# A change to a kernel

A Trainium2 kernel in raw Bass. Each change is traced through the code before it is run; then its result is given, and at the end why.

## The inputs

From the reference program:

~~~python
kernel_name = 'mk_xattn_ffn_d2_seqx_r4_407cd9'
~~~

The reference program's inputs, by name, type and shape:

~~~text
x: float32 [2, 1024, 256]
ctx_1024: float32 [2, 77, 256]
L0_xattn_w_q: float32 [256, 256]
L0_xattn_w_kv: float32 [256, 32]
L0_xattn_w_concat: float32 [256, 256]
L0_ffn_router_w: float32 [8, 256]
L0_ffn_gate_w: float32 [8, 1024, 256]
L0_ffn_up_w: float32 [8, 1024, 256]
L0_ffn_down_w: float32 [8, 256, 1024]
L1_xattn_Wq: float32 [256, 256]
L1_xattn_bq: float32 [256]
L1_xattn_Wk: float32 [256, 256]
L1_xattn_bk: float32 [256]
L1_xattn_Wv: float32 [256, 256]
L1_xattn_bv: float32 [256]
L1_ffn_gate_w: float32 [8, 256]
L1_ffn_w1: float32 [8, 256, 256]
L1_ffn_w2: float32 [8, 256, 256]
L1_ffn_w3: float32 [8, 256, 256]
L1_ffn_w1s: float32 [1, 256, 256]
L1_ffn_w2s: float32 [1, 256, 256]
L1_ffn_w3s: float32 [1, 256, 256]
~~~

## The kernel

This version passes the check below. Parts that the changes do not touch are left out, as marked.

~~~python
import numpy as np
import concourse.bass as bass
from concourse import mybir
from contextlib import ExitStack
P = 128
D = 256
KC = D // P
BATCH, SEQ, NKEY = 2, 1024, 77
NT = BATCH * SEQ // P
GT = 4
NG = NT // GT
GW = GT * P
HEADS, DH = 16, 16
HG = 3
HU = 6
UK = HU * DH
UM = UK + HU
UW = HU * NKEY
KD = 72
NW = -(-UW // P)
# ... lines 21 to 30 left out
E = 8
# ... lines 32 to 40 left out
SLOT = [SPAN[:t].count(2) if SPAN[t] == 2 else PAIRS + SPAN[:t].count(1) for t in range(T0)]
# ... lines 42 to 52 left out
EPS = 1e-5
class Count:
    def __init__(self, sem):
        self.sem, self.base, self.n, self.start = sem, 0, 0, 0
# ... lines 57 to 67 left out
def build_program(nc, A):
# ... lines 69 to 72 left out
    with ctx:
        sem = lambda name: ctx.enter_context(nc.semaphore(name))
# ... lines 75 to 79 left out
        def sb(name, shape, dt=f32, stack=ctx):
            return stack.enter_context(nc.sbuf_tensor(name, shape, dt))
        ident = sb("ident", [P, P])
# ... lines 83 to 90 left out
        ones = sb("ones", [P, P])
# ... lines 92 to 96 left out
        rowm = sb("rowm", [P, NW, HU])
        ctxT = sb("ctxT", [P, KC, BATCH * NKEY])
        wkv = sb("wkv", [P, KC, 2 * DH])
        rw = sb("rw", [P, 2, KC, E])
# ... lines 101 to 109 left out
        x_all = sb("x_all", [P, NT, D])
        lg = sb("lg", [P, NT, E])
        mhalf = sb("mhalf", [P, GT])
# ... lines 113 to 119 stand in the diff
        na = norm_set("a", sb("x_a", [P, GT, D]), sb("t_hi_a", [P, KC, GW], f32r), sb("t_lo_a", [P, KC, GW], f32r))
        nb = norm_set("b", xnb[:, 0:GT, :], tb_hi[:, 0, :, :], tb_hi[:, 1, :, :])
# ... lines 122 to 124 left out
        nm1 = sb("nm1", [P, 2, GT])
# ... lines 126 to 186 left out
        vraw = sb("vraw", [P, BATCH, NW, UM], f32, early)
# ... lines 188 to 213 left out
        ws_hi, ws_lo = shared_weights(w_hi), shared_weights(w_lo)
# ... lines 215 to 221 left out
        wsr = wr[:, 0:2, :].rearrange("p b n -> p (b n)")[:, 0:3 * KC * D].rearrange("p (w c n) -> p w c n", w=3, c=KC)
# ... lines 223 to 231 left out
            return wr[:, TOP * (g - 2) + c, :].rearrange("p (t d) -> p t d", d=D)
        ps = ctx.enter_context(nc.psum_tensor("ps", [P, 8, 512], f32))
# ... lines 234 to 249 stand in the diff
        def at(r, k):
            return FIRST_ROUTE[k] if r is r1 else 0
        ws_ok, ws_mm, mw_ok = sem("ws_ok"), sem("ws_mm"), sem("mw_ok")
        lt_mm, lt_cp, st_mm, x2d_ok = sem("lt_mm"), sem("lt_cp"), sem("st_mm"), sem("x2d_ok")
# ... lines 254 to 261 stand in the diff
            if n == 0:
                d.update({k: [sem(f"f{n}_{k}{p}") for p in range(2)] for k in ("x_in", "y_st")})
            return d
        f0, f1 = ffn_sems(0), ffn_sems(1)
        x1_in, y1_st = [sem(f"x1_in{k}") for k in range(XRING)], [sem(f"y1_st{k}") for k in range(RING)]
        w_in = [sem(f"w_in_{b}") for b in range(NB0)]
        xs_ok = sem("xs_ok")
        wd_hi, wd_lo = sem("wd_hi"), sem("wd_lo")
        nm_ok = sem("nm_ok")
        passed = sem("passed")
        block = ctx.enter_context(nc.Block())
        def mm(out, w, x, start, stop):
            return nc.tensor.matmul(out, w, x, start=start, stop=stop, skip_group_check=True)
# ... lines 275 to 311 left out
        def b_tile(a, n=E):
            return a.rearrange("p (t o) -> p t o", o=1).to_broadcast([P, a.shape[1], n])
# ... lines 314 to 351 left out
        def bank_of(kind, n):
            return POOLED[turns.index((kind, n)) % len(POOLED)]
# ... lines 354 to 383 left out
        def _(sp):
# ... lines 385 to 400 left out
            with sp.Fori(0, NG) as g:
                sp.wait_ge(nb["xn"], g + 1)
                sp.dma_start(rows(xn_d, g), nb["x"][:, :, :]).then_inc(xn_st, 16)
                sp.dma_start(rows(xn_d, g + NG), nb["x"][:, :, :]).then_inc(xn_st, 16)
# ... lines 405 to 417 left out
            sp.dma_start(wsr, A["ws"]).then_inc(ws_in, 16)
# ... lines 419 to 425 left out
            for g in range(NG):
                sp.wait_ge(xs_ok, TOP * g + 1)
                sp.dma_start(rows(xm_d, g), once[g][:, :, :]).then_inc(xn_st, 16)
                sp.wait_ge(xs_ok, TOP * g + 2)
                sp.dma_start(rows(xm_d, NG + g), xnb[:, g * GT:(g + 1) * GT, :]).then_inc(xn_st, 16)
# ... lines 431 to 444 left out
            for g in range(NG):
                sp.wait_ge(x5_ok, g + 1)
                sp.dma_start(rows(out_d, g), group(x_all, g)).then_inc(so_st, 16)
            for s, v in ((so_st, 16 * NG), (xn_st, 64 * NG)):
                sp.wait_ge(s, v)
        @block.gpsimd
        def _(pool):
            g = nc.gpsimd
            ch = Count(pool_ch)
            def link(ins):
                ins.then_inc(ch.sem, 1)
                pool.wait_ge(ch.sem, ch.up())
# ... lines 457 to 464 stand in the diff
            g.memset(mhalf[:, :], -0.5).then_inc(ident_ok, 1)
# ... lines 466 to 478 left out
            ins.then_inc(ctx_ok, 1)
# ... lines 480 to 488 left out
            pool.wait_ge(na["rstd"], 1)
            link(g.memset(q_lo[UK:UM, 0:HG, :].bitcast(f32), 0.0))
            g.memset(q_lo[P // 2:UK, HG - 1, :].bitcast(f32), 0.0).then_inc(const_ok, 1)
# ... lines 492 to 577 left out
            def add_experts(g):
# ... lines 579 to 581 left out
                nc.gpsimd.tensor_tensor(x2g, x2g, landed_last(g, 1), ALU.add).then_inc(x2_ok, 1)
            def root_of(n, k, gr):
                q = gr % 2
                pool.wait_ge(n["var"], NG + gr + 1)
                g.tensor_tensor(rs1[k][:, q, :], rs1[k][:, q, :], mhalf[:, :], ALU.pow).then_inc(n["rstd"], 1)
# ... lines 587 to 596 left out
            pool.wait_ge(xn_st, 64 * NG)
# ... lines 598 to 619 left out
        def _(act):
            s = nc.scalar
            def copy(o, i):
                return s.activation(o, i, ACT.Copy)
            def split_hi(n, k, b0, to=None):
                for c in range(KC):
                    act.wait_ge(n["mm"], KC * k + c + 1)
                    copy((to or n)["t_hi"][:, c, :], ps[:, b0 + c, :]).then_inc(n["hi"], 1)
# ... lines 628 to 634 stand in the diff
            def rows_hi(g):
                if g >= 1:
                    act.wait_ge(q_mm, KC * g)
                for c in range(KC):
                    act.wait_ge(na["mm"], KC * g + c + 1)
                    copy(na["t_hi"][:, c, :], ps[:, bank_of("x", KC * g + c + 1), :]).then_inc(na["hi"], 1)
            def queries_hi(u, piece=0):
# ... lines 642 to 644 left out
                copy(q_hi[to, slot_of(u), :], ps[rows_, bank_of("q", n), :]).then_inc(q_hs, 1)
            def sums(u):
# ... lines 647 to 650 left out
                copy(den[0:h, u % 2, :], ps[UK:UK + h, 3 + u % 2, :]).then_inc(dn_ok, 1)
            def shares(u):
# ... lines 653 to 656 left out
                copy(rb[0:k, u % 2, :], ps[0:k, bank_of("d", u + 1), :]).then_inc(rb_ok, 1)
            def outputs_hi(g, c):
# ... lines 659 to 661 left out
                copy(a_hi[:, g % 2, c, :], a32[:, c, :]).then_inc(a_hs, 1)
            def turned_hi(g):
                for c in range(KC):
                    act.wait_ge(nb["mm"], KC * g + c + 1)
                    copy(nb["t_hi"][:, c, :], ps[:, bank_of("y", KC * g + c + 1), :]).then_inc(nb["hi"], 1)
            def copy_logits(k, bank_):
                act.wait_ge(lt_mm, k + 1)
                copy(lgT[:, :], ps[0:E, bank_, :]).then_inc(lt_cp, 1)
            def exponents(r, k):
                act.wait_ge(r["sub"], at(r, "sub") + k + 1)
# ... lines 672 to 678 stand in the diff
            queries_hi(0)
            queries_hi(1, 0)
# ... lines 681 to 683 left out
            for b in range(SG * (NG + 2)):
# ... lines 685 to 704 left out
                    sums(HG * g)
                if st == 5 and g >= 2:
                    turned_hi(g - 2)
                if st == 7 and g >= 2:
                    copy_logits(g - 2, bank_of("l", g - 1))
                if st == 2 and g == NG + 1:
                    exponents(r0, 0)
                if b < NBLK:
                    w = width(UNIT[b], b - FIRST[UNIT[b]])
                    act.wait_ge(s_mm, b + 1)
                    if b >= 3:
                        act.wait_ge(p_ls, b - 2)
                    s.activation(p32[0:w, b % 3, :], ps[0:w, b % 2, :], ACT.Exp, scale=DH ** -0.5)
                    if b >= 4:
                        act.wait_ge(pv_mm, b - 3)
                    s.activation(p_hi[0:w, b % 4, :], ps[0:w, b % 2, :], ACT.Exp, scale=DH ** -0.5).then_inc(p_ex, 1)
                if st == 3 and 1 <= g <= NG:
                    outputs_hi(g - 1, 0)
                if st == 6 and 1 <= g <= NG:
                    outputs_hi(g - 1, 1)
# ... lines 725 to 739 stand in the diff
                copy(w_hi[:, b, :], wr[:, b, :]).then_inc(f0["w_hi"], 1)
            def x_hi0(t):
                n = SPAN[t] * P
                act.wait_ge(f0["xt_mm"], t + 1)
                copy(xe_hi[:, t % 2, :, 0:n], ps[:, 6 + t % 2, 0:KC * n].rearrange("p (c n) -> p c n", c=KC)
                     ).then_inc(f0["xt_hi"], 1)
            def y0(t):
# ... lines 747 to 750 left out
                for half in range(SPAN[t]):
                    act.wait_ge(f0["d_mm"], halves(t, half))
                    s.activation(ye[:, t % 2, half, :], ps[:, 4 + half, 0:D], ACT.Copy,
                                 scale=mw_t[:, SLOT[t]:SLOT[t] + 1]).then_inc(f0["y_ok"], 1)
            def pair0(t):
                after, more = t > 0 and SPAN[t - 1] == 1, t + 1 < T0
                for q in range(G0):
# ... lines 758 to 771 left out
                    copy(h_hi[:, q, :, :].rearrange("p c n -> p (c n)"), hf[:, q % 2, :]).then_inc(f0["h_hi"], 1)
# ... lines 773 to 799 left out
            def turned_h_hi(t, k):
                act.wait_ge(ht_mm, 2 * SPAN[:t].count(1) + k + 1)
                copy(h_hi[:, k, :, :].rearrange("p c n -> p (c n)"), ps[:, (5, 6 + t % 2)[k], :]).then_inc(f0["h_hi"], 1)
# ... lines 803 to 805 left out
                    x_hi0(0)
            for t in range(T0):
# ... lines 808 to 814 stand in the diff
                    act.wait_ge(st_mm, g)
                for c in range(KC):
                    act.wait_ge(na["mm"], KC * (NG + g) + c + 1)
                    copy(na["t_hi"][:, c, :], ps[:, 3 * (g % 2) + c, :]).then_inc(na["hi"], 1)
            def weigh(g):
# ... lines 820 to 823 left out
                for j in range(GT):
                    s.activation(p1[:, g % 2, j, 0:NKEY], p1[:, g % 2, j, 0:NKEY], ACT.Exp,
                                 bias=m1[:, g % 2, j:j + 1], accum_out=den1[:, g % 2, j:j + 1]
                                 ).then_inc(l_exp, 1)
            def turned_hi1(g):
# ... lines 829 to 831 left out
                copy(pt1_hi[:, :, :].rearrange("p c n -> p (c n)"), ps[0:NKEY, 3 * (g % 2) + 2, :]).then_inc(p1_hs, 1)
            def normed_rows(g):
                act.wait_ge(nm_ok, g + 1)
                for j in range(GT):
                    ins = s.activation(xnb[:, g * GT + j, :], x_all[:, g * GT + j, :], ACT.Identity, bias=nm1[:, g % 2, j:j + 1],
                                       scale=rs1["b"][:, g % 2, j:j + 1])
                ins.then_inc(nb["xn"], 1)
            def normed_hi(g):
                for c in range(KC):
                    act.wait_ge(nb["mm"], KC * (NG + g) + c + 1)
                    copy(tb_hi[:, g, c, :], ps[:, banks_turned(g) + c, :]).then_inc(nb["hi"], 1)
            def copy_logits1(g):
# ... lines 844 to 846 left out
                copy(lgT[:, :], ps[0:E, 6, :]).then_inc(lt_cp, 1)
            def gate_shared(g, i):
                act.wait_ge(sgu_mm, KC * g + i + 1)
                if g:
                    act.wait_ge(shf_ok, KC * (g - 1) + i + 1)
                s.activation(sgs[:, i, :], ps[:, bank_shared(g, i), :], ACT.Silu).then_inc(ss_ok, 1)
            def shared_hi(g):
                for i in range(KC):
                    act.wait_ge(shf_ok, KC * g + i + 1)
                    if g == NG - 1:
                        act.wait_ge(f1["d_mm"], T0)
                    elif g >= 1:
                        act.wait_ge(sd_mm, 2 * g)
                    copy(shared_part(h_hi, g)[:, i, :], hfs[:, i, :]).then_inc(sh_hi, 1)
# ... lines 861 to 910 left out
            def tile1(t):
# ... lines 912 to 918 left out
                if SPAN[t] == 2:
                    act.wait_ge(f1["h_mul"], t + 1)
                    copy(h_hi[:, p, :, :].rearrange("p c n -> p (c n)"), hf[:, p, :]).then_inc(f1["h_hi"], 1)
                else:
                    act.wait_ge(ht_mm, 2 * SINGLES + SPAN[:t].count(1) + 1)
                    copy(h_hi[:, p, :, 0:P], ps[:, 2 * p + 1, 0:2 * P].rearrange("p (c n) -> p c n", c=2)).then_inc(f1["h_hi"], 1)
# ... lines 925 to 949 left out
        def _(dve):
            v = nc.vector
            ch = Count(dve_ch)
            def link(ins):
                ins.then_inc(ch.sem, 1)
                dve.wait_ge(ch.sem, ch.up())
            def sub(o, a, b):
                return v.tensor_tensor(o, a, b, ALU.subtract)
            def statistics(n, src):
                alone(dve)
                for j in range(GT):
                    ins = v.bn_stats(n["st"][:, j, :], src(j))
                link(ins)
                alone(dve)
                for j in range(GT):
                    ins = v.bn_aggr(n["mv"][:, j, :], n["st"][:, j, :])
                ins.then_inc(n["var"], 1)
# ... lines 967 to 973 stand in the diff
                d = to or n
                for c in range(KC):
                    dve.wait_ge(n["hi"], KC * k + c + 1)
                    sub(d["t_lo"][:, c, :], ps[:, b0 + c, :], d["t_hi"][:, c, :]).then_inc(n["lo"], 1)
            def tile_of(g):
                return lambda j: x_all[:, ds(g * GT + j, 1), :].rearrange("p a d -> p (a d)")
            dve.wait_ge(c_in, 32)
            v.tensor_copy(wk_rep[:, :, :].rearrange("p c (h d) -> p c h d", d=DH),
                          wkv[:, :, 0:DH].rearrange("p c (o d) -> p c o d", o=1).to_broadcast([P, KC, HU, DH])
                          ).then_inc(wk_ok, 1)
# ... lines 984 to 995 stand in the diff
            dve.wait_ge(ws0_hi, 1)
# ... lines 997 to 1009 stand in the diff
            def rows_lo(g):
                for c in range(KC):
                    dve.wait_ge(na["hi"], KC * g + c + 1)
                    sub(na["t_lo"][:, c, :], ps[:, bank_of("x", KC * g + c + 1), :], na["t_hi"][:, c, :]
                        ).then_inc(na["lo"], 1)
            def queries_lo(u, piece=0):
                to, c, rows_ = PIECES[u % HG][piece]
                dve.wait_ge(q_hs, parts_done(u) - len(PIECES[u % HG]) + piece + 1)
                sub(q_lo[to, slot_of(u), :], ps[rows_, bank_of("q", KC * (u // HG) + c + 1), :], q_hi[to, slot_of(u), :]
# ... lines 1019 to 1027 left out
            def place_max(u):
                dve.wait_ge(mt_mm, u + 1)
                v.tensor_copy(q_hi[UK:UK + HEADS_OF[u], slot_of(u), :], ps[0:HEADS_OF[u], bank_of("t", u + 1), :]).then_inc(mt_ok, 1)
# ... lines 1031 to 1038 left out
            def outputs(u):
# ... lines 1040 to 1043 left out
                for of, c, to in PIECES[u % HG]:
                    v.tensor_tensor(a32[to, c, :], ps[of, 3 + u % 2, :], rb[of, u % 2, :], ALU.mult).then_inc(a_ok, 1)
            def residual(g, h):
                dve.wait_ge(cc_mm, 2 * g + h + 1)
                x2t = x_all[:, g * GT + 2 * h:g * GT + 2 * h + 2, :]
                v.tensor_tensor(x2t, ps[:, bank_of("c", 2 * g + h + 1), :].rearrange("p (t d) -> p t d", t=2), x2t, ALU.add
                                ).then_inc(x1_ok, 1)
            def turned_lo(g):
                for c in range(KC):
                    dve.wait_ge(nb["hi"], KC * g + c + 1)
                    sub(nb["t_lo"][:, c, :], ps[:, bank_of("y", KC * g + c + 1), :], nb["t_hi"][:, c, :]).then_inc(nb["lo"], 1)
            def exceed(r, k):
                ts = chosen(r, k)
                link(v.tensor_reduce(mx[:, ts], lg[:, ts, :], AX.X, ALU.max))
                sub(pr[:, ts, :], lg[:, ts, :], b_tile(mx[:, ts])).then_inc(r["sub"], 1)
            def choose_first(r, k):
                ts = chosen(r, k)
                dve.wait_ge(r["sub"], at(r, "sub") + k + 1)
# ... lines 1062 to 1064 left out
            def choose_second(r, k):
# ... lines 1066 to 1073 left out
                v.tensor_tensor(msk[:, ts, :], oh[:, 0, ts, :], oh[:, 1, ts, :], ALU.add).then_inc(r["msk"], 1)
            def scores_of(r, k):
                ts = chosen(r, k)
                link(v.tensor_reduce(top[:, 0, ts], ex[:, ts, :], AX.X, ALU.add))
                link(v.reciprocal(top[:, 0, ts], top[:, 0, ts]))
                v.tensor_tensor(top[:, 1, ts], top[:, 1, ts], top[:, 0, ts], ALU.mult).then_inc(r["top"], 1)
            def choose(r, k):
                choose_first(r, k)
                choose_second(r, k)
                if r is r1:
# ... lines 1084 to 1091 stand in the diff
            sub(k_lo[0:UK, :, :], kraw[:, :, :], k_hi[0:UK, :, :])
            block_lo(0)
# ... lines 1094 to 1102 left out
            dve.wait_ge(const_ok, 4)
            place_max(0)
# ... lines 1105 to 1110 stand in the diff
                g, st = divmod(b, SG)
                if st == 1 and 1 <= g <= NG:
# ... lines 1113 to 1151 left out
                if st == 0 and g >= 2:
                    residual(g - 2, 1)
# ... lines 1154 to 1165 stand in the diff
                if st == 8 and g >= 2 and g != NG:
                    keep_logits(g - 2)
                if st == 2 and g == NG + 1:
                    keep_logits(NG - 2)
                    dve.wait_ge(lg_ok, NG - 1)
                    exceed(r0, 0)
                    choose_first(r0, 0)
                if st == 6 and g == NG + 1:
                    choose_second(r0, 0)
                if b == 7:
                    dve.wait_ge(ws0_hi, 2)
                    sub(wc_lo[:, :, :], wraw2[:, :, :], wc_hi[:, :, :])
                    sub(rw_lo[:, :, :, :], rw[:, :, :, :], rw_hi[:, :, :, :]).then_inc(ws0_lo, 1)
                if b == NBLK + 4:
                    dve.wait_ge(l1_in, 96)
                    link(v.tensor_reduce(wq_mean[:, :], w1qT, AX.X, ALU.add))
                    link(v.tensor_scalar(wq_mean[:, :], wq_mean[:, :], 1.0 / D, None, ALU.mult))
# ... lines 1183 to 1189 stand in the diff
                if b == NBLK + 7:
                    for c in range(KC):
                        v.tensor_copy(g_lo[:, c, :, NKEY:KP], zpad[:, 0:BATCH].rearrange("p (b k) -> p b k", b=BATCH))
                        v.tensor_copy(g_hi[:, c, :, NKEY:KP], zpad[:, 0:BATCH].rearrange("p (b k) -> p b k", b=BATCH)
                                      ).then_inc(vg_lo, 1)
                    dve.wait_ge(vg_hi, 1)
                    sub(vp_lo[:, :, :], ps[0:NKEY, 1, :].rearrange("p (b n) -> p b n", b=BATCH), vp_hi[:, :, :]).then_inc(vg_lo, 1)
                    dve.wait_ge(vg_hi, 1 + KC)
                    for c in range(KC):
                        sub(g_lo[:, c, :, 0:NKEY], ps[:, 0, c * D:c * D + BATCH * NKEY].rearrange("p (b k) -> p b k", b=BATCH),
                            g_hi[:, c, :, 0:NKEY])
                    v.tensor_scalar(c0_b[:, :, :], ps[:, 0, :].rearrange("p (b n) -> p b n", b=BATCH)[:, :, BATCH * NKEY:(BATCH + 1) * NKEY],
                                    D ** -0.5, None, ALU.mult).then_inc(vg_lo, 1)
            def place(n, r):
# ... lines 1204 to 1243 left out
                v.tensor_scalar(eid[n][:, :], eid_f[0:1, :], -float(E - 1), None, ALU.add).then_inc(r["eid"], 1)
            def tables(n, r):
# ... lines 1246 to 1249 left out
                v.tensor_scalar(gat[n][:, 0:COLS], fnd[:, :], -1.0, 0.0, ALU.add, ALU.max).then_inc(r["tab"], 1)
                link(v.scalar_tensor_tensor(unused[:, :], fnd[:, :], 0.0, pad1[:, :], ALU.is_equal, ALU.mult))
                v.scalar_tensor_tensor(sca[n][:, 0:COLS], fnd[:, :], -1.0, unused[:, :], ALU.add, ALU.add).then_inc(r["tab"], 1)
            def sum_weights():
# ... lines 1254 to 1256 left out
                link(v.tensor_tensor(wts[:, 1, :], top[:, 1, :], wts[:, 0, :], ALU.mult))
                link(v.tensor_tensor(key[:, :, :], oh[:, 0, :, :], b_tile(wts[:, 0, :]), ALU.mult))
                link(v.tensor_tensor(tmp3[:, :, :], oh[:, 1, :, :], b_tile(wts[:, 1, :]), ALU.mult))
                link(v.tensor_tensor(key[:, :, :], key[:, :, :], tmp3[:, :, :], ALU.add))
                v.tensor_reduce(wsum[:, :], key[:, :, :].rearrange("p t e -> p e t"), AX.X, ALU.add).then_inc(ws_ok, 1)
            def mean_weights():
                dve.wait_ge(ws_mm, 1)
                link(v.tensor_scalar(d_e[:, :], n_e[:, :], 1.0, None, ALU.max))
                link(v.reciprocal(d_e[:, :], d_e[:, :]))
                link(v.tensor_tensor(mw_e[:, :], ps[:, 7, 0:E], d_e[:, :], ALU.mult))
# ... lines 1267 to 1272 stand in the diff
            place(0, r0)
            tables(0, r0)
            sum_weights()
            def w0_lo(t, b):
                dve.wait_ge(f0["w_hi"], parted(t, b))
                sub(w_lo[:, b, :], wr[:, b, :], w_hi[:, b, :]).then_inc(f0["w_lo"], 1)
            def x_lo0(t):
                n = SPAN[t] * P
                dve.wait_ge(f0["xt_hi"], t + 1)
                sub(xe_lo[:, t % 2, :, 0:n], ps[:, 6 + t % 2, 0:KC * n].rearrange("p (c n) -> p c n", c=KC),
# ... lines 1283 to 1287 left out
            def pair0(t):
                after = t > 0 and SPAN[t - 1] == 1
                for q in range(G0):
                    dve.wait_ge(f0["silu"], G0 * t + q + 1)
                    v.tensor_tensor(hf[:, q % 2, :], ps[:, 2 + q % 2, :], sg[:, q % 2, :], ALU.mult).then_inc(f0["h_mul"], 1)
# ... lines 1293 to 1314 left out
            def single0(t):
                on = t + 1 < T0
                for q in range(G0):
                    dve.wait_ge(f0["silu"], G0 * t + q + 1)
                    v.tensor_tensor(hf[:, q // 2, (q % 2) * FT:(q % 2 + 1) * FT], ps[:, (0, 2, 1, 3)[q], FT:2 * FT],
                                    sg[:, q // 2, (q % 2) * FT:(q % 2 + 1) * FT], ALU.mult).then_inc(f0["h_mul"], 1)
# ... lines 1321 to 1333 left out
                if b == 2:
                    x_lo0(0)
# ... lines 1336 to 1343 stand in the diff
                ins = v.tensor_tensor(x2g, x2g, landed_last(g, c), ALU.add)
# ... lines 1345 to 1349 left out
            def statistics1(n, k, g):
# ... lines 1351 to 1356 left out
                if g >= 2:
                    dve.wait_ge(n["rstd"], NG + g - 1)
                    if k == "b":
                        dve.wait_ge(n["xn"], NG + g - 1)
# ... lines 1361 to 1366 left out
                v.tensor_scalar(rs1[k][:, q, :], mv1[k][:, q, :, 1], EPS, None, ALU.add).then_inc(n["var"], 1)
            def shift_of(g):
                dve.wait_ge(nb["rstd"], NG + g + 1)
                v.scalar_tensor_tensor(nm1[:, g % 2, :], mv1["b"][:, g % 2, :, 0], -1.0, rs1["b"][:, g % 2, :], ALU.mult, ALU.mult
                                       ).then_inc(nm_ok, 1)
            def keyed_lo(g):
                for c in range(KC):
                    dve.wait_ge(na["hi"], KC * (NG + g) + c + 1)
                    sub(na["t_lo"][:, c, :], ps[:, 3 * (g % 2) + c, :], na["t_hi"][:, c, :]).then_inc(na["lo"], 1)
            def top_of1(g):
                q = g % 2
                dve.wait_ge(st_mm, g + 1)
                dve.wait_ge(na["rstd"], NG + g + 1)
# ... lines 1380 to 1391 left out
            def residual1(g):
                dve.wait_ge(l_exp, GT * (g + 1))
                link(v.reciprocal(den1[:, g % 2, :], den1[:, g % 2, :]))
                for j in range(GT):
                    dve.wait_ge(o1_mm, GT * g + 2 * (j // 2) + 2)
                    xt = x_all[:, g * GT + j, :]
                    v.scalar_tensor_tensor(xt, ps[:, 3 * (g % 2) + j // 2, (j % 2) * D:(j % 2 + 1) * D],
                                           den1[:, g % 2, j:j + 1], xt, ALU.mult, ALU.add).then_inc(x3_ok, 1)
# ... lines 1400 to 1518 left out
            dve.wait_ge(sgu_mm, KC)
# ... lines 1520 to 1525 left out
            dve.wait_ge(sgu_mm, KC * 2)
            for t in range(T0):
                tile1(t)
            def add_last(g):
# ... lines 1530 to 1532 left out
                v.tensor_tensor(x5g, x5g, landed_late(g, 1), ALU.add).then_inc(x5_ok, 1)
# ... lines 1534 to 1542 left out
            dve.wait_ge(so_ok, 2 * NG)
# ... lines 1544 to 1546 left out
        def _(pe):
            T = nc.tensor
            def transpose_group(n, k, b0):
                pe.wait_ge(n["xn"], k + 1)
                for c in range(KC):
                    for j in range(GT):
                        ins = T.transpose(ps[:, b0 + c, j * P:(j + 1) * P], n["x"][:, j, c * P:(c + 1) * P], ident[:, :])
                    ins.then_inc(n["mm"], 1)
            def w3(wh, wl, xh, xl, cols_w, cols_x):
                return [(wh[:, c, cols_w], wl[:, c, cols_w], xh[:, c, cols_x], xl[:, c, cols_x]) for c in range(KC)]
            pe.wait_ge(c_in, 32)
# ... lines 1558 to 1564 stand in the diff
                    at, w = (b * NW + j) * DH, min(P, UW - P * j)
# ... lines 1566 to 1572 stand in the diff
                for e in range(KC):
# ... lines 1574 to 1587 stand in the diff
                        mm(ps[:, 0, b * D + BATCH * NKEY:b * D + (BATCH + 1) * NKEY], bq_rep[:, e, :], kpT[:, e, b * NKEY:(b + 1) * NKEY],
                           e == 0, e == KC - 1)
# ... lines 1590 to 1596 stand in the diff
                    bank_free(pe, "x", KC * g + c + 1)
                    for j in range(GT):
                        ins = T.transpose(ps[:, bank_of("x", KC * g + c + 1), j * P:(j + 1) * P],
                                          na["x"][:, j, c * P:(c + 1) * P], ident[:, :])
                    ins.then_inc(na["mm"], 1)
            def queries(g, c):
# ... lines 1603 to 1605 left out
                mm3(ps[:, bank_of("q", n), :], w3(wq_hi, wq_lo, na["t_hi"], na["t_lo"], slice(c * P, (c + 1) * P), slice(0, GW))
                    ).then_inc(q_mm, 1)
            def rough_scores(u, j):
# ... lines 1609 to 1611 left out
                mm(ps[:, bank_of("m", GT * u + j + 1), 0:n], q_hi[0:UK, slot_of(u), j * P:(j + 1) * P],
                   k_hi[0:UK, batch_of(u // HG), 0:n], True, True).then_inc(mx_mm, 1)
# ... lines 1614 to 1633 left out
            def idle_products(k):
                for _ in range(k):
                    mm(ps[:, 4, :], wq_hi[:, 0, 0:P], wq_hi[:, 0:2, :].rearrange("p c d -> p (c d)"), True, True)
            def idle_products0(k):
                for _ in range(k):
                    mm(ps[:, 4, :], tb_hi[:, 0, 0, 0:P], tb_hi[:, 0, 0, :], True, True)
            def idle_products1(k):
                for _ in range(k):
                    mm(ps[:, 5, :], xe_hi[:, 0, 0, 0:P], xe_hi[:, 0, :, :].rearrange("p c n -> p (c n)"), True, True)
            def idle_products2(k, b):
# ... lines 1644 to 1655 stand in the diff
                    pe.wait_ge(ws0_lo, 2)
                pe.wait_ge(a_ls, KC * (g + 1))
                bank_free(pe, "c", 2 * g + half + 1)
                for j in range(2):
                    at = slice((2 * half + j) * P, (2 * half + j + 1) * P)
                    ins = mm3x(ps[:, bank_of("c", 2 * g + half + 1), j * D:(j + 1) * D],
# ... lines 1662 to 1676 left out
            def values(b):
# ... lines 1678 to 1681 left out
                pe.wait_ge(p_ls, b + 1)
                if j == 0 and bt and not batch_of((u - 1) // HG):
# ... lines 1684 to 1689 stand in the diff
                mm(out, v_hi[0:w, bt, j, :], p_lo[0:w, b % 4, :], False, last).then_inc(pv_mm, 1)
            block_rows(0)
            turn_rows(0)
            block_rows(1)
            pe.wait_ge(ws0_lo, 1)
            queries(0, 0)
            pe.wait_ge(kv_hi, 1)
            for j in range(GT):
                rough_scores(0, j)
            queries(0, 1)
# ... lines 1700 to 1705 stand in the diff
                    bank_free(pe, "l", k + 1)
                pe.wait_ge(n["lo"], KC * (k + 1))
                mm3(ps[0:E, bank_, :], [(rw_hi[:, L, c, :], rw_lo[:, L, c, :], n["t_hi"][:, c, :], n["t_lo"][:, c, :])
                                        for c in range(KC)]).then_inc(lt_mm, 1)
            def logits_back(L, g, bank_):
                pe.wait_ge(lt_cp, L * NG + g + 1)
                if L and g >= 2:
                    pe.wait_ge(lg_ok, NG + g)
# ... lines 1714 to 1731 left out
            for b in range(SG * (NG + 2)):
# ... lines 1733 to 1742 left out
                if b == NBLK + LAG + 2:
                    pe.wait_ge(kp_sb, KC)
# ... lines 1745 to 1891 left out
            transpose0(0)
# ... lines 1893 to 1899 stand in the diff
                if g < 2:
# ... lines 1901 to 1904 left out
                for c in range(KC):
                    for j in range(GT):
                        ins = T.transpose(ps[:, b + c, j * P:(j + 1) * P], x_all[:, g * GT + j, c * P:(c + 1) * P], ident[:, :])
# ... lines 1908 to 1930 left out
            def turn_normed1(g):
                pe.wait_ge(nb["xn"], NG + g + 1)
                if g == 1:
                    pe.wait_ge(lg_ok, NG + g)
                if g >= 2:
                    pe.wait_ge(x3_ok, GT * NG)
                for c in range(KC):
                    for j in range(GT):
                        ins = T.transpose(ps[:, banks_turned(g) + c, j * P:(j + 1) * P], xnb[:, g * GT + j, c * P:(c + 1) * P], ident[:, :])
                    ins.then_inc(nb["mm"], 1)
            def logits1(g):
                pe.wait_ge(nb["lo"], KC * (NG + g + 1))
# ... lines 1943 to 1946 left out
            def shared(g, i, parts=range(2)):
                if g == 0:
                    pe.wait_ge(x3_ok, GT * NG)
                elif (g, i) == (1, 0):
                    pe.wait_ge(nb["lo"], KC * 2 * NG)
                else:
                    pe.wait_ge(shf_ok, KC * (g - 1) + i + 1)
# ... lines 1954 to 2134 left out
~~~

## The check

Each version is built for the chip and then run in the instruction-level simulator with its race detector on. The run must end, and the outputs must be finite and agree with the reference within bounds. A version can fail by a data race, a semaphore race, a deadlock, NaN or inf, wrong values, a read of memory that it has not written, or a refusal by the build. The simulator fills memory that was never written with NaN and refuses most reads of bytes that still belong to an earlier tile. The race detector takes semaphore waits and drains, with what follows from them, as order. Queue order serves between TensorE's matmuls and transposes, except in the row-tile case below; on another engine it does not order a compute instruction's write after an earlier compute instruction's read, whatever the distance. It also counts as data races, when nothing orders them, two engines on one PSUM bank and 32-partition quadrant, reads included; two matmuls from different row tiles of one tiling mode into one bank and quadrant; and two Pool instructions in which different Q7 cores both read or both write the same 16 partitions, the cores being counted from each operand's start partition. A wait on an engine's compute instruction covers its earlier compute instructions. Most reads of SBUF or PSUM bytes last written under another tensor's name are refused, padding included.

## Change 1, to the kernel above

~~~diff
--- before.py
+++ after.py
@@ -113,7 +113,7 @@
         xnb = sb("xnb", [P, NT, D])
         tb_hi = sb("tb_hi", [P, NG, KC, GW], f32r)
         def norm_set(n, x, t_hi, t_lo):
-            d = {k: sb(f"{k}_{n}", shape) for k, shape in (("st", [P, GT, 6]), ("mv", [P, GT, 2]), ("rs", [P, GT]))}
+            d = {k: sb(f"{k}_{n}", shape) for k, shape in (("st", [P, GT, 6]), ("mv", [P, GT, 2]), ("rs", [P, 2, GT]))}
             d.update(x=x, t_hi=t_hi, t_lo=t_lo)
             d.update({k: sem(f"n{n}_{k}") for k in ("var", "rstd", "xn", "mm", "hi", "lo")})
             return d
@@ -234,16 +234,17 @@
         x_first, x_in, c_in, w_in0, wc_in, l1_in, ws_in = sem("x_first"), sem("x_in"), sem("c_in"), sem("w_in0"), sem("wc_in"), sem("l1_in"), sem("ws_in")
         ident_ok, const_ok = sem("ident_ok"), sem("const_ok")
         pool_ch, dve_ch = sem("pool_ch"), sem("dve_ch")
-        wk_ok, ctx_ok, k_mm, v_mm, k_raw, v_raw, kv_hi, kv_lo = (sem(n) for n in (
-            "wk_ok", "ctx_ok", "k_mm", "v_mm", "k_raw", "v_raw", "kv_hi", "kv_lo"))
+        wk_ok, ctx_ok, kv_mm, kv_raw, kv_hi, kv_lo = (sem(n) for n in (
+            "wk_ok", "ctx_ok", "kv_mm", "kv_raw", "kv_hi", "kv_lo"))
         ws0_hi, ws0_lo = sem("ws0_hi"), sem("ws0_lo")
-        kp_mm, kp_sb, g_mm, v1_mm, vg_hi, vg_lo = (sem(n) for n in (
-            "kp_mm", "kp_sb", "g_mm", "v1_mm", "vg_hi", "vg_lo"))
+        kvg_mm, kp_sb, vg_hi, vg_lo = (sem(n) for n in (
+            "kvg_mm", "kp_sb", "vg_hi", "vg_lo"))
         q_mm, q_hs, q_ls, mx_mm, mx_ok, mt_mm, mt_ok, s_mm, p_ex, p_ls, pv_mm = (sem(n) for n in (
             "q_mm", "q_hs", "q_ls", "mx_mm", "mx_ok", "mt_mm", "mt_ok", "s_mm", "p_ex", "p_ls", "pv_mm"))
         dn_ok, dt_mm, rc_ok, wd_ok, bc_mm, rb_ok, a_ok, a_hs, a_ls = (sem(n) for n in ("dn_ok", "dt_mm", "rc_ok", "wd_ok", "bc_mm", "rb_ok", "a_ok", "a_hs", "a_ls"))
         cc_mm, x1_ok, xn_st, ht_mm = (sem(n) for n in ("cc_mm", "x1_ok", "xn_st", "ht_mm"))
         lg_mm, lg_ok = sem("lg_mm"), sem("lg_ok")
+        rw_mm, rw_ok, nm0_ok = sem("rw_mm"), sem("rw_ok"), sem("nm0_ok")
         r0 = {k: sem(f"r_{k}") for k in ("sub", "exp", "msk", "mm", "hot", "inv", "eid", "tab", "top")}
         r1 = dict(r0)
         FIRST_ROUTE = dict(sub=2, exp=2, msk=2, mm=1, hot=2, inv=1, eid=1, tab=2, top=0)
@@ -254,8 +255,8 @@
         yl_in, x2_ok, x5_ok = [sem(f"yl_in{b}") for b in range(NG)], sem("x2_ok"), sem("x5_ok")
         l_max, l_exp, p1_mm, p1_hs, p1_ls, o1_mm, x3_ok = (sem(n) for n in (
             "l_max", "l_exp", "p1_mm", "p1_hs", "p1_ls", "o1_mm", "x3_ok"))
-        sgu_mm, ss_ok, shf_ok, sh_hi, sh_lo, sd_mm, so_ok, so_st, wss_hi, wss_lo = (sem(n) for n in (
-            "sgu_mm", "ss_ok", "shf_ok", "sh_hi", "sh_lo", "sd_mm", "so_ok", "so_st", "wss_hi", "wss_lo"))
+        sgu_mm, ss_ok, shf_ok, sh_hi, sh_lo, sd_mm, so_ok, so_st = (sem(n) for n in (
+            "sgu_mm", "ss_ok", "shf_ok", "sh_hi", "sh_lo", "sd_mm", "so_ok", "so_st"))
         def ffn_sems(n):
             d = {k: sem(f"f{n}_{k}") for k in ("w_hi", "w_lo", "xt_mm", "xt_hi", "xt_lo", "gu_mm",
                                                "silu", "h_mul", "h_hi", "h_lo", "d_mm", "y_ok")}
@@ -457,8 +458,9 @@
             def root(n, k):
                 pool.wait_ge(n["var"], k + 1)
                 alone(pool)
-                link(g.tensor_scalar(n["rs"][:, :], n["mv"][:, :, 1], EPS, None, ALU.add))
-                g.tensor_tensor(n["rs"][:, :], n["rs"][:, :], mhalf[:, :], ALU.pow).then_inc(n["rstd"], 1)
+                rs = n["rs"][:, k % 2, :]
+                link(g.tensor_scalar(rs, n["mv"][:, :, 1], EPS, None, ALU.add))
+                g.tensor_tensor(rs, rs, mhalf[:, :], ALU.pow).then_inc(n["rstd"], 1)
             link(g.memset(ones[:, :], 1.0))
             g.affine_select(out=ident[:, :], in_=ones[:, :], compare_op=ALU.is_equal, fill=0.0, base=0,
                             pattern=[[1, P]], channel_multiplier=-1)
@@ -628,7 +630,7 @@
             act.wait_ge(const_ok, 1)
             for b in range(BATCH):
                 copy(k_hi[UK:UM, b, :], nege[:, :])
-            act.wait_ge(k_raw, 1)
+            act.wait_ge(kv_raw, 1)
             copy(k_hi[0:UK, :, :], kraw[:, :, :]).then_inc(kv_hi, 1)
             act.wait_ge(w_in0, 16)
             copy(wq_hi[:, :, :], wraw[:, :, :]).then_inc(ws0_hi, 1)
@@ -672,7 +674,7 @@
                 ts = chosen(r, k)
                 s.activation(ex[:, ts, :], pr[:, ts, :], ACT.Exp).then_inc(r["exp"], 1)
             def block_hi(b):
-                act.wait_ge(v_raw, b + 1)
+                act.wait_ge(kv_raw, b + 2)
                 copy(v_hi[:, b, :, :], vraw[:, b, :, :]).then_inc(kv_hi, 1)
             rows_hi(0)
             block_hi(0)
@@ -725,15 +727,23 @@
                 if b == 6:
                     act.wait_ge(wc_in, 16 * 2)
                     copy(wc_hi[:, :, :], wraw2[:, :, :])
+                    act.wait_ge(rw_ok, 1)
                     copy(rw_hi[:, :, :, :], rw[:, :, :, :]).then_inc(ws0_hi, 1)
                 if b == NBLK + 6:
-                    act.wait_ge(v1_mm, 1)
+                    act.wait_ge(kvg_mm, 2)
                     copy(vp_hi[:, :, :], ps[0:NKEY, 1, :].rearrange("p (b n) -> p b n", b=BATCH)).then_inc(vg_hi, 1)
-                    act.wait_ge(g_mm, KC)
+                    act.wait_ge(kvg_mm, 2 + KC)
                     for c in range(KC):
                         copy(g_hi[:, c, :, 0:NKEY], ps[:, 0, c * D:c * D + BATCH * NKEY].rearrange("p (b k) -> p b k", b=BATCH)
                              ).then_inc(vg_hi, 1)
             exponents(r0, 1)
+            act.wait_ge(nm0_ok, 1)
+            act.wait_ge(xn_st, 32 * (NG - 1))
+            for j in range(GT):
+                t = (NG - 1) * GT + j
+                ins = s.activation(nb["x"][:, j, :], x_all[:, t, :], ACT.Identity, bias=nm1[:, 0, j:j + 1],
+                                   scale=nb["rs"][:, (NG - 1) % 2, j:j + 1])
+            ins.then_inc(nb["xn"], 1)
             s.activation(warm[:, :], zpad[:, :], ACT.Silu)
             def w0_hi(t, b):
                 act.wait_ge(w_in[b], 16 * (t + 1))
@@ -808,7 +818,7 @@
                 (single0, pair0)[SPAN[t] - 1](t)
             y0(T0 - 1)
             act.wait_ge(ws_in, 16)
-            copy(ws_hi[:, :, :, :], wsr).then_inc(wss_hi, 1)
+            copy(ws_hi[:, :, :, :], wsr).then_inc(ws0_hi, 1)
             s.activation(warm[:, :], zpad[:, :], ACT.Exp)
             def keyed_hi(g):
                 if g >= 1:
@@ -967,7 +977,7 @@
             def normalise(n, k, src):
                 dve.wait_ge(n["rstd"], k + 1)
                 for j in range(GT):
-                    ins = v.tensor_scalar(n["x"][:, j, :], src(j), n["mv"][:, j, 0:1], n["rs"][:, j:j + 1],
+                    ins = v.tensor_scalar(n["x"][:, j, :], src(j), n["mv"][:, j, 0:1], n["rs"][:, k % 2, j:j + 1],
                                           ALU.subtract, ALU.mult)
                 ins.then_inc(n["xn"], 1)
             def split_lo(n, k, b0, to=None):
@@ -984,12 +994,12 @@
             v.memset(zpad[:, :], 0.0)
             v.memset(vraw[:, :, NW - 1, 0:UK], 0.0)
             dve.wait_ge(const_ok, 2)
-            dve.wait_ge(k_mm, 1)
+            dve.wait_ge(kv_mm, 1)
             for b in range(BATCH):
                 ins = v.tensor_tensor(kraw[:, b, :].rearrange("p (h k) -> p h k", k=NKEY),
                                       ps[0:UK, 0:1, b * NKEY:(b + 1) * NKEY].to_broadcast([UK, HU, NKEY]),
                                       bd[:, :].rearrange("p (h k) -> p h k", k=NKEY), ALU.mult)
-            ins.then_inc(k_raw, 1)
+            ins.then_inc(kv_raw, 1)
             dve.wait_ge(x_first, 16)
             statistics(na, tile_of(0))
             normalise(na, 0, tile_of(0))
@@ -997,13 +1007,13 @@
             sub(wq_lo[:, :, :], wraw[:, :, :], wq_hi[:, :, :]).then_inc(ws0_lo, 1)
             def block_values(b):
                 dve.wait_ge(const_ok, 3)
-                dve.wait_ge(v_mm, b + 1)
+                dve.wait_ge(kv_mm, b + 2)
                 for j in range(NW):
                     at, w = (b * NW + j) * DH, min(P, UW - P * j)
                     v.tensor_tensor(vraw[0:w, b, j, 0:UK].rearrange("p (h d) -> p h d", d=DH),
                                     ps[0:w, 1 + 3 * b:2 + 3 * b, at:at + DH].to_broadcast([w, HU, DH]),
                                     rowm[0:w, j, :].rearrange("p (h o) -> p h o", o=1).to_broadcast([w, HU, DH]), ALU.mult)
-                v.tensor_copy(vraw[:, b, :, UK:UM], rowm[:, :, :]).then_inc(v_raw, 1)
+                v.tensor_copy(vraw[:, b, :, UK:UM], rowm[:, :, :]).then_inc(kv_raw, 1)
             def block_lo(b):
                 dve.wait_ge(kv_hi, b + 2)
                 sub(v_lo[:, b, :, :], vraw[:, b, :, :], v_hi[:, b, :, :]).then_inc(kv_lo, 1)
@@ -1084,8 +1094,16 @@
                     scores_of(r, k)
             def keep_logits(g):
                 dve.wait_ge(lg_mm, g + 1)
-                v.tensor_copy(lg[:, g * GT:(g + 1) * GT, :],
-                              ps[:, bank_of("l", g + 1), 0:GT * E].rearrange("p (t e) -> p t e", e=E)).then_inc(lg_ok, 1)
+                dve.wait_ge(nb["rstd"], g + 1)
+                v.tensor_tensor(lg[:, g * GT:(g + 1) * GT, :],
+                                ps[:, bank_of("l", g + 1), 0:GT * E].rearrange("p (t e) -> p t e", e=E),
+                                b_tile(nb["rs"][:, g % 2, :]), ALU.mult).then_inc(lg_ok, 1)
+            def centre_router():
+                dve.wait_ge(rw_mm, 1)
+                for c in range(KC):
+                    ins = v.scalar_tensor_tensor(rw[:, :, c, :], ps[:, 3, 0:2 * E].rearrange("p (l e) -> p l e", e=E), -1.0 / D,
+                                                 rw[:, :, c, :], ALU.mult, ALU.add)
+                ins.then_inc(rw_ok, 1)
             block_values(0)
             rows_lo(0)
             dve.wait_ge(kv_hi, 1)
@@ -1105,6 +1123,7 @@
             queries_lo(1, 1)
             queries_lo(2)
             block_lo(1)
+            centre_router()
             for j in range(GT):
                 top_of(1, j)
             for b in range(SG * (NG + 2)):
@@ -1154,12 +1173,11 @@
                 if st == 1 and g >= 2:
                     dve.wait_ge(x1_ok, 2 * (g - 1))
                     statistics(nb, tile_of(g - 2))
-                if st == 3 and g >= 2:
+                if st == 3 and 2 <= g <= NG:
                     if g >= 3:
                         dve.wait_ge(xn_st, 32 * (g - 2))
-                        dve.wait_ge(nb["mm"], KC * (g - 2))
                     normalise(nb, g - 2, tile_of(g - 2))
-                if st == 5 and g >= 2:
+                if (st, g) == (2, NG + 1) or st == 5 and 2 <= g <= NG:
                     if g >= 3:
                         dve.wait_ge(lt_mm, g - 2)
                     turned_lo(g - 2)
@@ -1183,7 +1201,7 @@
                     for e in range(KC):
                         v.tensor_scalar(w1qT[:, e, :], w1qT[:, e, :], wq_mean[:, e:e + 1], D ** -0.5, ALU.subtract, ALU.mult)
                         v.tensor_copy(bq_rep[:, e, :], bq[:, e:e + 1].to_broadcast([P, P]))
-                    dve.wait_ge(kp_mm, 1)
+                    dve.wait_ge(kvg_mm, 1)
                     for c in range(KC):
                         v.tensor_scalar(kpT[:, c, :], ps[:, 0, c * D:c * D + BATCH * NKEY], bk[:, c:c + 1], None, ALU.add
                                         ).then_inc(kp_sb, 1)
@@ -1267,6 +1285,9 @@
                 link(v.tensor_tensor(cmp_m[:, :, :], iota_m[:, :, :], b_tile(eid_f[:, :]), ALU.is_equal))
                 link(v.tensor_tensor(cmp_m[:, :, :], cmp_m[:, :, :], b_row(mw_e[:, :], T0), ALU.mult))
                 v.tensor_reduce(mw_t[:, :], cmp_m[:, :, :], AX.X, ALU.add).then_inc(mw_ok, 1)
+            dve.wait_ge(nb["rstd"], NG)
+            v.scalar_tensor_tensor(nm1[:, 0, :], nb["mv"][:, :, 0], -1.0, nb["rs"][:, (NG - 1) % 2, :], ALU.mult, ALU.mult
+                                   ).then_inc(nm0_ok, 1)
             dve.wait_ge(lg_ok, NG)
             exceed(r0, 1)
             choose(r0, 1)
@@ -1336,8 +1357,8 @@
             mean_weights()
             for t in range(T0):
                 (single0, pair0)[SPAN[t] - 1](t)
-            dve.wait_ge(wss_hi, 1)
-            sub(ws_lo[:, :, :, :], wsr, ws_hi[:, :, :, :]).then_inc(wss_lo, 1)
+            dve.wait_ge(ws0_hi, 3)
+            sub(ws_lo[:, :, :, :], wsr, ws_hi[:, :, :, :]).then_inc(ws0_lo, 1)
             def add_rows(g, c):
                 dve.wait_ge(yl_in[g], 32)
                 x2g = x_all[:, g * GT:(g + 1) * GT, :]
@@ -1558,7 +1579,7 @@
             pe.wait_ge(wk_ok, 1)
             for c in range(KC):
                 ins = mm(ps[0:UK, 0, 0:BATCH * NKEY], wk_rep[:, c, :], ctxT[:, c, :], c == 0, c == KC - 1)
-            ins.then_inc(k_mm, 1)
+            ins.then_inc(kv_mm, 1)
             def block_rows(b):
                 pe.wait_ge(ctx_ok, 1)
                 for j in range(NW):
@@ -1566,7 +1587,7 @@
                     for c in range(KC):
                         ins = mm(ps[0:w, 1 + 3 * b, at:at + DH], ctx_rep[:, c, b, P * j:P * j + w], wkv[:, c, DH:2 * DH],
                                  c == 0, c == KC - 1)
-                ins.then_inc(v_mm, 1)
+                ins.then_inc(kv_mm, 1)
             pe.wait_ge(ident_ok, 1)
             def layer1_rows():
                 pe.wait_ge(l1_in, 96)
@@ -1574,14 +1595,14 @@
                     for c in range(KC):
                         ins = mm(ps[:, 0, e * D:e * D + BATCH * NKEY], w1k[:, c, e * P:(e + 1) * P], ctxT[:, c, :],
                                  c == 0, c == KC - 1)
-                ins.then_inc(kp_mm, 1)
+                ins.then_inc(kvg_mm, 1)
             def layer1_values():
                 for b in range(BATCH):
                     out = ps[0:NKEY, 1, b * D:(b + 1) * D]
                     mm(out, ones[0:1, 0:NKEY], bv[:, :], True, False)
                     for c in range(KC):
                         ins = mm(out, ctxT[:, c, b * NKEY:(b + 1) * NKEY], w1v[:, c, :], False, c == KC - 1)
-                ins.then_inc(v1_mm, 1)
+                ins.then_inc(kvg_mm, 1)
             def layer1_keys():
                 for b in range(BATCH):
                     for e in range(KC):
@@ -1590,7 +1611,7 @@
                 for c in range(KC):
                     for e in range(KC):
                         ins = mm(ps[:, 0, c * D:c * D + BATCH * NKEY], w1qT[:, e, c * P:(c + 1) * P], kpT[:, e, :], e == 0, e == KC - 1)
-                    ins.then_inc(g_mm, 1)
+                    ins.then_inc(kvg_mm, 1)
             def turn_rows(g):
                 pe.wait_ge(na["xn"], g + 1)
                 for c in range(KC):
@@ -1644,12 +1665,12 @@
                 for _ in range(k):
                     mm(ps[:, b, :], ws_hi[:, 0, 0, 0:P], ws_hi[:, 0:2, 0, :], True, True)
             def turn_normed(g):
-                pe.wait_ge(nb["xn"], g + 1)
+                pe.wait_ge(x1_ok, 2 * (g + 1))
                 for c in range(KC):
                     bank_free(pe, "y", KC * g + c + 1)
                     for j in range(GT):
                         ins = T.transpose(ps[:, bank_of("y", KC * g + c + 1), j * P:(j + 1) * P],
-                                          nb["x"][:, j, c * P:(c + 1) * P], ident[:, :])
+                                          x_all[:, g * GT + j, c * P:(c + 1) * P], ident[:, :])
                     ins.then_inc(nb["mm"], 1)
             def concat(g, half):
                 if g == 0 and half == 0:
@@ -1684,6 +1705,8 @@
                     pe.wait_ge(kv_lo, 2)
                 if j == 0 and u >= 2:
                     pe.wait_ge(a_ok, parts_done(u - 2))
+                if b == 0:
+                    pe.wait_ge(rw_ok, 1)
                 out, last = ps[0:UM, 3 + u % 2, :], b == FIRST[u + 1] - 1
                 mm(out, v_hi[0:w, bt, j, :], p_hi[0:w, b % 4, :], j == 0, False)
                 mm(out, v_lo[0:w, bt, j, :], p_hi[0:w, b % 4, :], False, False)
@@ -1700,6 +1723,10 @@
             turn_max(0)
             for j in range(GT):
                 rough_scores(1, j)
+            pe.wait_ge(wc_in, 16 * 2)
+            for c in range(KC):
+                ins = mm(ps[:, 3, 0:2 * E], ones[:, :], rw[:, :, c, :], c == 0, c == KC - 1)
+            ins.then_inc(rw_mm, 1)
             pe.wait_ge(kv_lo, 1)
             def logits(L, n, k, bank_):
                 if L == 0:
@@ -1893,7 +1920,7 @@
             for t in range(T0):
                 (single0, pair0)[SPAN[t] - 1](t)
             down_single(T0 - 1, 1)
-            pe.wait_ge(wss_lo, 1)
+            pe.wait_ge(ws0_lo, 3)
             pe.wait_ge(vg_lo, 2 + KC)
             def turn_summed(g):
                 b = 3 * (g % 2)
~~~

### Trace

1. The hunks, in order.
- `norm_set`: `rs` goes from [P, GT] to [P, 2, GT].
- Semaphores: `k_mm`/`v_mm` become `kv_mm`; `k_raw`/`v_raw` become `kv_raw`; `kp_mm`/`v1_mm`/`g_mm` become `kvg_mm`; `rw_mm`, `rw_ok` and `nm0_ok` are new; `wss_hi`/`wss_lo` fold into `ws0_hi`/`ws0_lo`.
- Pool `root`: works on `rs[:, k % 2, :]`.
- ACT: `kv_raw` waits of 1 and b + 2; a wait on `rw_ok` before `rw_hi`; `kvg_mm` waits of 2 and 2 + KC; four new Identity activations into `nb["x"]` after `exponents(r0, 1)`; third increment of `ws0_hi`.
- DVE: `normalise` indexes `rs`; renamed waits; `keep_logits` multiplies by `rs`; `centre_router` reads bank 3 and rewrites `rw`; `normalise` for nb stops at g = NG; `turned_lo` moves from st 5 to st 2 when g = NG+1; `nm1[:, 0, :]` is written; `ws0_hi` wait of 3.
- PE: renamed increments; `turn_normed` waits on `x1_ok` and transposes `x_all`; `values(0)` waits on `rw_ok`; ones × `rw` goes into bank 3; `ws0_lo` wait of 3.

2. Is the new arithmetic right? `ones` as stationary, summed over c, puts each router column's sum over 256 rows on every partition. `-1.0 / D` times that, added to `rw`, removes the column mean. Then rstd · Σ x·(w − mean w) equals Σ (x − mean x)·rstd·w. Layer 1 feeds normalised rows, whose sum is about zero, so centred weights serve there too.

3. Is the new matmul ordered? It reads `ones`, whose memset precedes the Pool instruction that increments `ident_ok`; PE has waited on `ident_ok`. It waits `wc_in` at 32, the same count ACT needs before `rw_hi`. Bank 3 is next written by unit 0's `values`, behind `if b == 0: pe.wait_ge(rw_ok, 1)`. DVE writes `rw` only after `rw_mm`, so PE's read is finished. The `scalar_tensor_tensor` has one PSUM input and one SBUF input, which is legal. ACT reads `rw` behind `rw_ok`, and DVE's later `rw_lo` read sits behind `ws0_hi` 2.

4. Could `centre_router` block PE? DVE waits `rw_mm` there before any `top_of(1, j)`, while PE issues `rough_scores(1, j)` before that matmul. The last of those four would need a pooled bank. With four banks, turn m8 follows t1, freed by `place_max(0)`, and m7 follows q2, freed by `queries_lo`; both precede `centre_router`. The POOLED list is left out, so the four is read only from banks 0, 1, 3 and 4 being otherwise used. This stays a small doubt.

5. Merged counts. `kv_mm`: keys give 1, `block_rows(0)` gives 2, `block_rows(1)` gives 3; the waits 1 and b + 2 match, all from PE. `kv_raw`: kraw 1, `block_values` 2 and 3, all from DVE. `ws0_hi`: wq 1, router 2, shared 3, all from ACT; `ws0_lo` likewise from DVE. `kvg_mm` assumes rows, values, keys in that order; the calls are left out.

6. `rs` slots, NG = 4. `keep_logits(0)` reads slot 0 at g = 2, st 8. `root(nb, 2)` rewrites slot 0 after `var` 3, which DVE gives after g = 4, st 1. `keep_logits(1)` at g = 3 precedes statistics 3 at g = 5. `keep_logits(2)` at g = 5, st 2 reads slot 0 while `root(nb, 3)` writes slot 1. No overlap.

7. The last group's rows on ACT. DVE writes `nm1` after `rstd` 4, then `nm0_ok`. ACT also waits `xn_st` 32·3 = 96: all six DMAs of the first three loop trips, so nobody still reads `nb["x"]`. The increment brings `nb["xn"]` to 4, which SP's fourth trip wants. The removed `nb["mm"]` wait guarded PE reads of `nb["x"]`; PE now reads `x_all` instead. `x1_ok` is incremented once per half, so 2·(g+1) means both halves of group g are final.

8. Does the moved `turned_lo` still follow its producer? At g = NG+1 = 5, st 2, DVE reaches
`if (st, g) == (2, NG + 1) or st == 5 and 2 <= g <= NG:` and calls `turned_lo(3)`. Its `lt_mm` wait of 3 concerns group 2's logits. It then runs `dve.wait_ge(nb["hi"], KC * k + c + 1)` in its own form with g = 3, c = 0: `nb["hi"]` ≥ 7. Three groups give only 6, so the seventh must come from ACT's `turned_hi(3)`.

9. Where does ACT issue `turned_hi(3)`? The printed line, not in the diff, is `if st == 5 and g >= 2: turned_hi(g - 2)`. For group 3 that is g = 5, st 5. Before it, at g = 5, st 2, ACT runs `if st == 2 and g == NG + 1: exponents(r0, 0)`. That begins with `act.wait_ge(r["sub"], at(r, "sub") + k + 1)`; `at` is 0 for r0, so the wait is for `sub` ≥ 1.

10. Who raises `sub` to 1? `exceed(r0, 0)` on DVE, in the branch `if st == 2 and g == NG + 1:`. In the loop body this branch comes after the `turned_lo` branch, in the same trip. DVE therefore stands at `nb["hi"]` ≥ 7 with `exceed(r0, 0)` still behind it in its queue.

11. Could anything break the ring? DVE waits for ACT's `turned_hi(3)`; ACT's queue is in order and stands in `exponents(r0, 0)`; that needs DVE's `exceed(r0, 0)`, behind `turned_lo(3)`. In the old code `turned_lo(3)` was at st 5, after `exceed`, so the ring was open. A second `turned_hi(3)` in the left-out ACT lines would have been in the passing kernel too, where the st 5 call already covers group 3 once. ACT's own `g, st` line is left out, but its guards use the same names over the same `range(SG * (NG + 2))`. PE cannot help, since neither semaphore is incremented by it.

12. Weighing. The centring, the bank 3 use, the slots and the ACT normalisation close on the printed lines; the pool size and the `kvg_mm` call order stay unseen. The ring between `nb["hi"]` 7 and `r_sub` 1 holds on every schedule, because both engines run their queues in order. The forecast is that DVE and ACT stop at g = 5, st 2, with every later stage waiting behind them: a deadlock.

Verdict before the run: it deadlocks (chance of passing: 4 in 100).

### Result

The version deadlocked.

~~~text
DeadlockException: Deadlock detected!
simulate(): machine quiescent with 28 timeline(s) still parked — deadlock:
  core 0 I-13287: parked on SemWait { wait: SyncWait { sync_type: semaphore, id: 108, ant_name: Some("nb_xn"), wait_mode: sem_ge_reg, wait_value: None, wait_reg: Some("SP_tmp_72") }, receive_overhead_ns: 0 }
  core 0 I-2341: parked on SemWait { wait: SyncWait { sync_type: semaphore, id: 171, ant_name: Some("r_tab"), wait_mode: sem_ge_imm, wait_value: Some(1), wait_reg: None }, receive_overhead_ns: 8 }
  core 0 I-3516: parked on SemWait { wait: SyncWait { sync_type: semaphore, id: 164, ant_name: Some("r_sub"), wait_mode: sem_ge_imm, wait_value: Some(1), wait_reg: None }, receive_overhead_ns: 8 }
  core 0 I-5322: parked on SemWait { wait: SyncWait { sync_type: semaphore, id: 110, ant_name: Some("nb_hi"), wait_mode: sem_ge_imm, wait_value: Some(7), wait_reg: None }, receive_overhead_ns: 7 }
[cut]
~~~

## Trying a fix

Steps 8 to 11 found it: the `nb_hi` wait for 7 is DVE in `turned_lo(3)`, the `r_sub` wait for 1 is ACT in `exponents(r0, 0)`. `turned_lo(3)` must again follow `exceed(r0, 0)`; moving `turned_hi` instead would rest on unseen bank turns.

~~~diff
--- before.py
+++ after.py
@@ -1178,5 +1178,5 @@
                         dve.wait_ge(xn_st, 32 * (g - 2))
                     normalise(nb, g - 2, tile_of(g - 2))
-                if (st, g) == (2, NG + 1) or st == 5 and 2 <= g <= NG:
+                if st == 5 and g >= 2:
                     if g >= 3:
                         dve.wait_ge(lt_mm, g - 2)
~~~

With `turned_lo(3)` back at stage 5, DVE raises `r_sub` to 1 at stage 2, ACT goes on to `turned_hi(3)`, and `nb_hi` reaches 7. PE still turns `x_all` without waiting for normalised rows, and the centring and scaling stay. The stop hid everything after that point: ACT's late rows, the folded `ws0_hi` counts and the numerical result. Their printed waits agree; the unseen order of `kvg_mm` calls is a small remaining risk. Chance of passing: 87 in 100.

The patched version passed the check.

The run confirms that restoring the guard cures the ring for the simulator; the patched version was not run on a chip. It gives up the earlier low split of the last group, and keeps the centring, the scaling and ACT's rows. "must again follow" is too strong: ACT's `exponents(r0, 0)` behind `turned_hi(3)` would open this ring too, though whether such a version runs to its end rests on left-out lines. Change 1 and the patched version differ in that guard alone; no other part of the change was tested by itself.

## Why change 1 failed

Two in-order queues stop for good when each waits for an increment that only an instruction later in the other's queue makes. Before the change `exceed` stood ahead of `turned_lo(3)`, which protected these lines.

A chip would likely hang too (not run): the Trainium skill's TensorE page calls the ScalarE and VectorE queues strict FIFO, and its page on debugging hangs names unsatisfiable semaphore waits as a cause.

The trace in hindsight. Steps 8 to 11 decided it, and they hold.

Step 4 rested on a guessed pool of four banks, and step 5 on the unprinted order of the `kvg_mm` calls. Step 11 took ACT's `g, st` from a left-out line. The parked waits lie far beyond `centre_router`, so its doubt about blocking closes. The patched version passes with the `kvg_mm` waits, the centring and the `rs` slots unchanged, which settles those for the simulator. The trace did not ask whether `keep_logits(NG - 2)` standing behind `turned_lo(3)` could block PE through a bank. The patched version puts it in front again, so its pass leaves that open.

To carry over. When a wait is moved earlier on one engine's queue, list what it now precedes there, then check whether the engine that must satisfy it first waits, earlier in its own queue, for one of those instructions, directly or through the waits of other engines.
